# Placement of the ternary feed-forward tail and of the next row load in the second layer's software pipeline

A Trainium2 kernel in raw Bass, reviewed for correctness before it was run.

## The reference

~~~python
import numpy as np
import jax
import jax.numpy as jnp
def _softmax(x, axis=-1):
    return jax.nn.softmax(x, axis=axis)
def _gelu(x):
    return jax.nn.gelu(x, approximate=True)
def _silu(x):
    return jax.nn.silu(x)
def _sigmoid(x):
    return jax.nn.sigmoid(x)
def _layernorm(x, axis=-1, eps=1e-05):
    m = jnp.mean(x, axis=axis, keepdims=True)
    v = jnp.var(x, axis=axis, keepdims=True)
    return (x - m) / jnp.sqrt(v + eps)
def _scatter_add(tgt, idx, src, axis=0):
    return tgt.at[idx].add(src)
def _segment_sum(src, seg, n):
    return jax.ops.segment_sum(src, seg, n)
kernel_name = 'mk_seq_preln_d2_jaxref_r4_dcb6ec'
def setup_inputs(seed: int=0):
    np.random.seed(seed)
    _w = jnp.asarray
    def _L0_attn_setup():
        import jax, jax.numpy as jnp
        import numpy as np
        B, T, D, H = (4, 512, 256, 16)
        HEAD_DIM = D // H
        LOCAL_WINDOW = 128
        def _rotate_half(t):
            t1, t2 = jnp.split(t, 2, axis=-1)
            return jnp.concatenate([-t2, t1], axis=-1)
        def _apply_rope(q, k):
            Tq, d = (q.shape[2], q.shape[3])
            half = d // 2
            theta = 1.0 / 10000.0 ** (jnp.arange(half, dtype=jnp.float32) / half)
            pos = jnp.arange(Tq, dtype=jnp.float32)
            freqs = pos[:, None] * theta[None, :]
            freqs = jnp.concatenate([freqs, freqs], axis=-1)
            cos = jnp.cos(freqs)[None, None]
            sin = jnp.sin(freqs)[None, None]
            q = q * cos + _rotate_half(q) * sin
            k = k * cos + _rotate_half(k) * sin
            return (q, k)
        key = jax.random.key(seed)
        k1, k2, k3 = jax.random.split(key, 3)
        x = jax.random.normal(k1, (B, T, D), dtype=jnp.float32)
        Wqkv = jax.random.normal(k2, (D, 3 * D), dtype=jnp.float32) * 0.02
        Wout = jax.random.normal(k3, (D, D), dtype=jnp.float32) * 0.02
        return {'x': x, 'Wqkv': Wqkv, 'Wout': Wout}
    _L0_attn_in = _L0_attn_setup()
    def _L0_ffn_setup():
        import jax, jax.numpy as jnp
        import numpy as np
        D, H, N, K = (256, 512, 8, 2)
        B, S = (4, 512)
        key = jax.random.key(seed)
        ks = jax.random.split(key, 4)
        x = jax.random.normal(ks[0], (B, S, D), dtype=jnp.float32)
        Wr = jax.random.normal(ks[1], (N, D), dtype=jnp.float32) / np.sqrt(D)
        br = jnp.zeros((N,), jnp.float32)
        Wl1 = jax.random.normal(ks[2], (N, D, 2 * H), dtype=jnp.float32) / np.sqrt(D)
        bl1 = jnp.zeros((N, 2 * H), jnp.float32)
        Wl2 = jax.random.normal(ks[3], (N, H, D), dtype=jnp.float32) / np.sqrt(H)
        bl2 = jnp.zeros((N, D), jnp.float32)
        biases_N = jnp.zeros((N,), jnp.float32)
        return {'x': x, 'Wr': Wr, 'br': br, 'Wl1': Wl1, 'bl1': bl1, 'Wl2': Wl2, 'bl2': bl2, 'biases_N': biases_N}
    _L0_ffn_in = _L0_ffn_setup()
    def _L1_attn_setup():
        import jax, jax.numpy as jnp
        import numpy as np
        import math
        NUM_HEADS = 16
        DIM = 256
        DH = DIM // NUM_HEADS
        THETA = 10000.0
        SCALE_BASE = 512.0
        def _rotate_half(x):
            x = x.reshape(*x.shape[:-1], -1, 2)
            x1, x2 = (x[..., 0], x[..., 1])
            return jnp.stack((-x2, x1), axis=-1).reshape(*x1.shape[:-1], -1)
        def _xpos_rotate(q, k):
            s = q.shape[2]
            t = jnp.arange(s, dtype=jnp.float32)
            inv_freq = 1.0 / THETA ** (jnp.arange(0, DH, 2, dtype=jnp.float32) / DH)
            freqs = t[:, None] * inv_freq[None, :]
            freqs = jnp.repeat(freqs, 2, axis=-1)
            cos, sin = (jnp.cos(freqs), jnp.sin(freqs))
            base = (jnp.arange(0, DH, 2, dtype=jnp.float32) + 0.4 * DH) / (1.4 * DH)
            power = (t - s // 2) / SCALE_BASE
            scale = base[None, :] ** power[:, None]
            scale = jnp.concatenate((scale, scale), axis=-1)
            q = q * cos * scale + _rotate_half(q) * sin * scale
            inv_scale = 1.0 / scale
            k = k * cos * inv_scale + _rotate_half(k) * sin * inv_scale
            return (q, k)
        key = jax.random.key(seed)
        ks = jax.random.split(key, 5)
        b, s = (2, 512)
        w_scale = DIM ** (-0.5)
        return {'x': jax.random.normal(ks[0], (b, s, DIM), jnp.float32), 'Wq': jax.random.normal(ks[1], (DIM, DIM), jnp.float32) * w_scale, 'bq': jnp.zeros((DIM,), jnp.float32), 'Wk': jax.random.normal(ks[2], (DIM, DIM), jnp.float32) * w_scale, 'bk': jnp.zeros((DIM,), jnp.float32), 'Wv': jax.random.normal(ks[3], (DIM, DIM), jnp.float32) * w_scale, 'bv': jnp.zeros((DIM,), jnp.float32), 'Wo': jax.random.normal(ks[4], (DIM, DIM), jnp.float32) * w_scale, 'bo': jnp.zeros((DIM,), jnp.float32)}
    _L1_attn_in = _L1_attn_setup()
    def _L1_ffn_setup():
        import jax, jax.numpy as jnp
        import numpy as np
        EPS = 1e-05
        @jax.custom_vjp
        def ste_quantize(w):
            scale = jnp.maximum(jnp.mean(jnp.abs(w)), EPS)
            return jnp.clip(jnp.round(w / scale), -1.0, 1.0)
        def _ste_fwd(w):
            return (ste_quantize(w), None)
        def _ste_bwd(_, g):
            return (g,)
        ste_quantize.defvjp(_ste_fwd, _ste_bwd)
        key = jax.random.key(seed)
        k1, k2 = jax.random.split(key)
        x = jax.random.normal(k1, (8, 2048, 256), dtype=jnp.float32)
        weight = jax.random.normal(k2, (256, 256), dtype=jnp.float32) * 0.02
        return {'x': x, 'weight': weight}
    _L1_ffn_in = _L1_ffn_setup()
    _d = {'L0_attn_x': _L0_attn_in['x'], 'L0_attn_Wqkv': _L0_attn_in['Wqkv'], 'L0_attn_Wout': _L0_attn_in['Wout'], 'L0_ffn_Wr': _L0_ffn_in['Wr'], 'L0_ffn_br': _L0_ffn_in['br'], 'L0_ffn_Wl1': _L0_ffn_in['Wl1'], 'L0_ffn_bl1': _L0_ffn_in['bl1'], 'L0_ffn_Wl2': _L0_ffn_in['Wl2'], 'L0_ffn_bl2': _L0_ffn_in['bl2'], 'L0_ffn_biases_N': _L0_ffn_in['biases_N'], 'L1_attn_Wq': _L1_attn_in['Wq'], 'L1_attn_bq': _L1_attn_in['bq'], 'L1_attn_Wk': _L1_attn_in['Wk'], 'L1_attn_bk': _L1_attn_in['bk'], 'L1_attn_Wv': _L1_attn_in['Wv'], 'L1_attn_bv': _L1_attn_in['bv'], 'L1_attn_Wo': _L1_attn_in['Wo'], 'L1_attn_bo': _L1_attn_in['bo'], 'L1_ffn_weight': _L1_ffn_in['weight']}
    _x0 = _d['L0_attn_x']
    _d['L0_attn_x'] = jax.random.normal(jax.random.fold_in(jax.random.key(seed), 1), (16, 512, 256), dtype=_x0.dtype)
    del _x0
    return _d
def reference(L0_attn_x, L0_attn_Wqkv, L0_attn_Wout, L0_ffn_Wr, L0_ffn_br, L0_ffn_Wl1, L0_ffn_bl1, L0_ffn_Wl2, L0_ffn_bl2, L0_ffn_biases_N, L1_attn_Wq, L1_attn_bq, L1_attn_Wk, L1_attn_bk, L1_attn_Wv, L1_attn_bv, L1_attn_Wo, L1_attn_bo, L1_ffn_weight):
    def _L0_attn_ref(x, Wqkv, Wout):
        import jax, jax.numpy as jnp
        import numpy as np
        B, T, D, H = (4, 512, 256, 16)
        HEAD_DIM = D // H
        LOCAL_WINDOW = 128
        def _rotate_half(t):
            t1, t2 = jnp.split(t, 2, axis=-1)
            return jnp.concatenate([-t2, t1], axis=-1)
        def _apply_rope(q, k):
            Tq, d = (q.shape[2], q.shape[3])
            half = d // 2
            theta = 1.0 / 10000.0 ** (jnp.arange(half, dtype=jnp.float32) / half)
            pos = jnp.arange(Tq, dtype=jnp.float32)
            freqs = pos[:, None] * theta[None, :]
            freqs = jnp.concatenate([freqs, freqs], axis=-1)
            cos = jnp.cos(freqs)[None, None]
            sin = jnp.sin(freqs)[None, None]
            q = q * cos + _rotate_half(q) * sin
            k = k * cos + _rotate_half(k) * sin
            return (q, k)
        Bx, Tx, C = x.shape
        h, d, w = (H, HEAD_DIM, LOCAL_WINDOW)
        qkv = x @ Wqkv
        q, k, v = jnp.split(qkv, 3, axis=-1)
        q = q.reshape(Bx, Tx, h, d).transpose(0, 2, 1, 3)
        k = k.reshape(Bx, Tx, h, d).transpose(0, 2, 1, 3)
        v = v.reshape(Bx, Tx, h, d).transpose(0, 2, 1, 3)
        q, k = _apply_rope(q, k)
        idx = jnp.arange(Tx)
        dist = idx[None, :] - idx[:, None]
        allowed = (dist <= 0) & (dist >= -(w - 1))
        scores = jnp.einsum('bhqd,bhkd->bhqk', q, k) / jnp.sqrt(jnp.float32(d))
        scores = jnp.where(allowed[None, None], scores, -jnp.inf)
        weights = jax.nn.softmax(scores, axis=-1)
        out = jnp.einsum('bhqk,bhkd->bhqd', weights, v)
        out = out.transpose(0, 2, 1, 3).reshape(Bx, Tx, C)
        return out @ Wout
    def _L0_ffn_ref(x, Wr, br, Wl1, bl1, Wl2, bl2, biases_N):
        import jax, jax.numpy as jnp
        import numpy as np
        D, H, N, K = (256, 512, 8, 2)
        B, S = (4, 512)
        Bb, Ss, Dd = x.shape
        scores_BSN = jnp.einsum('bsd,nd->bsn', x, Wr) + br
        w_BSN = jax.nn.softmax(scores_BSN, axis=-1)
        _, idx_BSK = jax.lax.top_k(scores_BSN + biases_N[None, None, :], K)
        val_BSK = jnp.take_along_axis(w_BSN, idx_BSK, axis=-1)
        val_BSK = val_BSK / jnp.sum(val_BSK, axis=-1, keepdims=True)
        M = Bb * Ss
        x_MD = x.reshape(M, Dd)
        idx_MK = idx_BSK.reshape(M, K)
        val_MK = val_BSK.reshape(M, K)
        h_NM2H = jnp.einsum('md,ndh->nmh', x_MD, Wl1) + bl1[:, None, :]
        a_NMH, b_NMH = (h_NM2H[..., :H], h_NM2H[..., H:])
        y_NMD = jnp.einsum('nmh,nhd->nmd', jax.nn.silu(a_NMH) * b_NMH, Wl2) + bl2[:, None, :]
        ew_MN = jnp.zeros((M, N), x.dtype)
        ew_MN = ew_MN.at[jnp.arange(M)[:, None], idx_MK].set(val_MK)
        y_MD = jnp.einsum('mn,nmd->md', ew_MN, y_NMD)
        return y_MD.reshape(Bb, Ss, Dd)
    def _L1_attn_ref(x, Wq, bq, Wk, bk, Wv, bv, Wo, bo):
        import jax, jax.numpy as jnp
        import numpy as np
        import math
        NUM_HEADS = 16
        DIM = 256
        DH = DIM // NUM_HEADS
        THETA = 10000.0
        SCALE_BASE = 512.0
        def _rotate_half(x):
            x = x.reshape(*x.shape[:-1], -1, 2)
            x1, x2 = (x[..., 0], x[..., 1])
            return jnp.stack((-x2, x1), axis=-1).reshape(*x1.shape[:-1], -1)
        def _xpos_rotate(q, k):
            s = q.shape[2]
            t = jnp.arange(s, dtype=jnp.float32)
            inv_freq = 1.0 / THETA ** (jnp.arange(0, DH, 2, dtype=jnp.float32) / DH)
            freqs = t[:, None] * inv_freq[None, :]
            freqs = jnp.repeat(freqs, 2, axis=-1)
            cos, sin = (jnp.cos(freqs), jnp.sin(freqs))
            base = (jnp.arange(0, DH, 2, dtype=jnp.float32) + 0.4 * DH) / (1.4 * DH)
            power = (t - s // 2) / SCALE_BASE
            scale = base[None, :] ** power[:, None]
            scale = jnp.concatenate((scale, scale), axis=-1)
            q = q * cos * scale + _rotate_half(q) * sin * scale
            inv_scale = 1.0 / scale
            k = k * cos * inv_scale + _rotate_half(k) * sin * inv_scale
            return (q, k)
        b, s, _ = x.shape
        def split_heads(t):
            return t.reshape(b, s, NUM_HEADS, DH).transpose(0, 2, 1, 3)
        q_mat = split_heads(x @ Wq.T + bq)
        k_mat = split_heads(x @ Wv.T + bv)
        v_mat = split_heads(x @ Wk.T + bk)
        q_mat, k_mat = _xpos_rotate(q_mat, k_mat)
        scores = jnp.einsum('bhqd,bhkd->bhqk', q_mat, k_mat) / math.sqrt(DH * NUM_HEADS)
        causal = jnp.tril(jnp.ones((s, s), dtype=bool))
        scores = jnp.where(causal[None, None], scores, -jnp.inf)
        weights = jax.nn.softmax(scores, axis=-1)
        inter = jnp.einsum('bhqk,bhkd->bhqd', weights, v_mat)
        inter = inter.transpose(0, 2, 1, 3).reshape(b, s, DIM)
        return inter @ Wo.T + bo
    def _L1_ffn_ref(x, weight):
        import jax, jax.numpy as jnp
        import numpy as np
        EPS = 1e-05
        @jax.custom_vjp
        def ste_quantize(w):
            scale = jnp.maximum(jnp.mean(jnp.abs(w)), EPS)
            return jnp.clip(jnp.round(w / scale), -1.0, 1.0)
        def _ste_fwd(w):
            return (ste_quantize(w), None)
        def _ste_bwd(_, g):
            return (g,)
        ste_quantize.defvjp(_ste_fwd, _ste_bwd)
        w_ternary = ste_quantize(weight)
        scale = jnp.maximum(jnp.mean(jnp.abs(weight)), EPS)
        return jnp.einsum('bsi,oi->bso', x, w_ternary * scale)
    x = L0_attn_x
    x = x + _L0_attn_ref(_layernorm(x, axis=-1), L0_attn_Wqkv, L0_attn_Wout)
    x = x + _L0_ffn_ref(_layernorm(x, axis=-1), L0_ffn_Wr, L0_ffn_br, L0_ffn_Wl1, L0_ffn_bl1, L0_ffn_Wl2, L0_ffn_bl2, L0_ffn_biases_N)
    x = x + _L1_attn_ref(_layernorm(x, axis=-1), L1_attn_Wq, L1_attn_bq, L1_attn_Wk, L1_attn_bk, L1_attn_Wv, L1_attn_bv, L1_attn_Wo, L1_attn_bo)
    x = x + _L1_ffn_ref(_layernorm(x, axis=-1), L1_ffn_weight)
    return x
_drawn_inputs = setup_inputs
def setup_inputs(seed=0):
    import zlib
    import numpy as np
    out = dict(_drawn_inputs(seed))
    spreads = {'L0_ffn_br': (0.0, 0.1),
     'L0_ffn_bl1': (0.0, 0.1),
     'L0_ffn_bl2': (0.0, 0.1),
     'L0_ffn_biases_N': (0.0, 0.1),
     'L1_attn_bq': (0.0, 2.0),
     'L1_attn_bk': (0.0, 0.1),
     'L1_attn_bv': (0.0, 2.0),
     'L1_attn_bo': (0.0, 0.1)}
    factors = {}
    for name, (base, spread) in spreads.items():
        noise = np.random.default_rng([zlib.crc32(name.encode()), seed]).standard_normal(out[name].shape)
        drawn = base * np.exp(spread * noise) if base else spread * noise
        out[name] = jnp.asarray(drawn.astype(out[name].dtype))
    for name, factor in factors.items():
        out[name] = (out[name] * factor).astype(out[name].dtype)
    return out
~~~

## The kernel before

This version passed the check below.

Parts that the change does not touch are left out, as marked.

~~~python
import numpy as np
import concourse.bass as bass
from concourse import mybir
from contextlib import ExitStack
F32 = mybir.dt.float32
F32R = mybir.dt.float32r
BF16 = mybir.dt.bfloat16
I32 = mybir.dt.int32
ALU = mybir.AluOpType
ACT = mybir.ActivationFunctionType
AX = mybir.AxisListType
B, T, D = 16, 512, 256
P = 128
NT = T // P
KC = D // P
H, DH = 16, 16
HG = 4
NG = H // HG
NE, FF = 8, 512
EPS = 1e-5
WINDOW = 128
MASKED = -1e30
STORED = (((0, 3), (0, 2), (0, 1)), ((0, 1), (0, 1), (0, 1), (1, 1), (1, 1), (2, 1)))
STORED_AT = ((0, 3, 5), (0, 1, 2, 3, 4, 5))
NR = 6
VW = DH + 1
RING = 4
ROWS = NR * DH
AUG = ROWS + 2
class Seq:
    def __init__(self, pair, c):
        self.pair, self.c = pair, c
    def __add__(self, n):
        return Seq(self.pair, self.c + n)
    @property
    def slot(self):
        return self.c % 2
    def index(self):
        return self.c if self.pair is None else self.pair * 2 + self.c
    def count(self, per_seq, n=0):
        rest = self.c * per_seq + n
        return max(rest, 0) if self.pair is None else self.pair * (2 * per_seq) + rest
    def slot_count(self, per_use):
        rest = (self.c // 2 + 1) * per_use
        return max(rest, 0) if self.pair is None else self.pair * per_use + rest
def fresh(engine):
    engine.get_value_cache().nocache = True
def bank_steps(first, width):
    out = []
    for b in range(NT):
        w = width(b)
        per = 512 // w
        out += [(b, h, per, first(b), w) for h in range(0, HG, per)]
    return out
def merged(lists):
    out = []
    for items in lists:
        out += items
    return [step for _, _, step in sorted((pos, n, step) for n, (pos, step) in enumerate(out))]
def counted(order, kinds):
    return {st: n for n, st in enumerate(st for st in order if st[0] in kinds)}
held = {}
def attention(nc, name, *args):
    held["attention"] = (name,) + args
def pipeline(nc, name, x_in, x_out, w_all, w_out, tables, biases, window, scale, consts, routed, mixed, ternary_w):
    ident_d, identb_d, masks_d = consts
    if window:
        s_steps = bank_steps(lambda b: max(0, b - 1) * P, lambda b: min(2, b + 1) * P)
        t_steps = bank_steps(lambda b: b * P, lambda b: min(2, NT - b) * P)
    else:
        s_steps = bank_steps(lambda b: 0, lambda b: (b + 1) * P)
        t_steps = bank_steps(lambda b: b * P, lambda b: (NT - b) * P)
    NSG = len(s_steps)
    NS = NSG * NG
    p_width = [w for b, h, per, q0, w in t_steps if h == 0]
    NTAB = tables.shape[0]
    parts_d = nc.dram_tensor(f"{name}_parts_dram", [2, 2, NR, 2, P, T], BF16, kind="Internal").ap()
    def main_steps(i):
        units = [(g, b) for g in range(NG) for b in range(NT)]
        t_of = {b: [k for k, st in enumerate(t_steps) if st[0] == b] for b in range(NT)}
        def scores(u):
            return [(t_steps[k][2] * t_steps[k][4] + 256, ("T", i, u[0], k)) for k in t_of[u[1]]]
        timed = scores(units[0])
        for n, u in enumerate(units):
            nxt = scores(units[n + 1]) if n + 1 < len(units) else []
            timed += nxt[:1] + [(4 * p_width[u[1]], ("PV", i) + u)] + nxt[1:]
        total, at, out = sum(c for c, _ in timed), 0, []
        for c, st in timed:
            out.append(((at + c / 2) / total, st))
            at += c
        return out
    def turn(i):
        s, m, o = i + 1, i + 2, i - 1
        out = []
        if 0 <= i < B:
            out += [(0.05, ("minus", i, 1, 0)), (0.19, ("minus", i, 1, 1))]
            main = main_steps(i)
            out += main
            done = {st[2]: pos for pos, st in main if st[0] == "PV" and st[3] == NT - 1}
            for g in range(NG):
                out.append((done[g] + 0.001, ("sums", i, g)))
                if g < NG - 1:
                    out += [(done[g] + 0.035, ("flip", i, g)), (done[g] + 0.055, ("scale", i, g))]
        if 0 <= o < B:
            out += [(0.02, ("flip", o, NG - 1)), (0.04, ("scale", o, NG - 1)), (0.08, ("back", o, 0)),
                    (0.105, ("back", o, 1)), (0.13, ("out", o, 0)), (0.15, ("out", o, 1)), (0.155, ("add", o, 0)),
                    (0.175, ("add", o, 1))]
            out += [(0.185 + 0.015 * t, ("stats2", o, t)) for t in range(NT)] + [(0.235, ("aggr2", o))]
            if routed:
                out += [(0.28 + 0.02 * t, ("norm2", o, t)) for t in range(NT)]
                out += [(0.18, ("y", o)), (0.54, ("turn2", o, 0)), (0.56, ("turn2", o, 1)), (0.64, ("score", o)),
                        (0.736, ("exp2", o)), (0.842, ("place", o))]
                out += [(0.70 + 0.0142 * k, ("gates", o, k)) for k in range(20)]
            else:
                out += [(0.255 + 0.015 * t, ("norm2", o, t)) for t in range(NT)]
                out += [(0.33, ("turn2", o, 0)), (0.345, ("turn2", o, 1)), (0.39, ("last", o, 0)), (0.405, ("last", o, 1)),
                        (0.42, ("final", o, 0)), (0.435, ("final", o, 1)), (0.44, ("y", o))]
        if routed and 0 <= i - 2 < B:
            out += [(0.20 + 0.055 * k, ("scatter", i - 2, k)) for k in range(2 * NT)]
        if routed:
            for j, at in ((2 * i, 0.14), (2 * i + 1, 0.40)):
                if 0 <= j < NE * NW // WCOLS:
                    out += [(at, ("fetch", j)), (at + 0.16, ("high", j)), (at + 0.17, ("rest", j)), (at + 0.20, ("keep", j))]
            if i == B:
                out.append((0.03, ("pads",)))
        if 0 <= s < B:
            lo, hi = 0.03, 0.97
            out += [(lo + (hi - lo) * (k + 0.5) / NS, ("S", s, k // NSG, k % NSG)) for k in range(NS)]
            out += [(0.01, ("v", s)), (0.035, ("vcopy", s, 0)), (0.055, ("vcopy", s, 1)), (0.575 if mixed else 0.505, ("minus", s, 0, 0)), (0.68, ("minus", s, 0, 1))]
        for n, back in ((m, 1), (m + 1, 0)):
            if not 0 <= n < B or n == m and m and not mixed:
                continue
            if mixed:
                steps = [(0.455, ("load", n)), (1.07, ("aggr", n))]
                for t in range(NT):
                    steps += [(0.60 + 0.02 * t, ("gather", n, 0, t)), (0.76 + 0.03 * t, ("mix", n, 0, t)),
                              (0.78 + 0.03 * t, ("gather", n, 1, t)), (0.91 + 0.025 * t, ("mix", n, 1, t)),
                              (1.0 + 0.015 * t, ("stats", n, t))]
            else:
                steps = [(0.55, ("load", n)), (0.88, ("aggr", n))] + [(0.80 + 0.02 * t, ("stats", n, t)) for t in range(NT)]
            out += [(at - back, st) for at, st in steps if n == 0 and back or n and int(at) == back]
        if biases and 0 <= m < B:
            out.append((0.70, ("shift", m)))
        if biases and m == 0:
            out.append((0.22, ("bias",)))
        if mixed and s == 0:
            out.append((0.0, ("quantise",)))
        if 0 <= m < B:
            out += [(0.12 + 0.015 * t if mixed else 0.125 + 0.015 * t, ("norm", m, t)) for t in range(NT)]
            out += [(0.205, ("turn", m, 0)), (0.22, ("turn", m, 1))]
            for a in range(2):
                p = 0.265 + 0.18 * a if mixed else 0.27 + 0.13 * a
                out += [(p, ("project", m, a)), (p + 0.04, ("rope", m, a, 0)), (p + 0.065, ("rope", m, a, 1)),
                        (p + 0.15, ("part", m, a, 0)), (p + 0.21, ("part", m, a, 1)), (p + 0.27, ("store", m, a))]
            out += [(0.72 + 0.04 * g, ("stack", m, g)) for g in range(NG - 1)] + [(1.0, ("stack", m, NG - 1))]
        return out
    order = []
    for i in range(-2, B + 2):
        order += merged([turn(i)])
    bank_use = counted([st for st in order if not (st[0] in ("turn", "out", "turn2", "last") and st[2])],
                       ("v", "turn", "project", "out", "turn2", "score", "last"))
    flip_use = counted([st for st in order if st[0] != "minus" or st[3]], ("flip", "back", "minus"))
    exps_before = {st: sum(other[0] == "T" for other in order[:n]) for n, st in enumerate(order) if st[0] == "scatter"}
    ctx = ExitStack()
    with ctx:
        def sb(n, shape, dt=F32):
            return ctx.enter_context(nc.sbuf_tensor(f"{name}_{n}", shape, dt))
        semaphores = []
        def give_back():
            nc.clear_and_free_semaphores(semaphores)
            nc.all_engine_barrier()
        ctx.callback(give_back)
        def sem(n):
            semaphores.append(nc.alloc_semaphore(name=f"{name}_{n}"))
            return semaphores[-1]
        bank = [ctx.enter_context(nc.psum_tensor(f"{name}_bank{i}", [P, 512], F32)) for i in range(8)]
        WB, SB_, TB_, PVB, TRB = bank[0:2], bank[2:4], bank[4:6], bank[6], bank[7]
        wh = sb("wh", [P, KC, 3 * D], F32R)
        wl = sb("wl", [P, KC, 3 * D], F32R)
        wo = sb("wo", [P, KC, D])
        tab = sb("tab", [P, NTAB, T])
        ident = sb("ident", [P, P])
        identb = sb("identb", [P, P], BF16)
        mask = sb("mask", [P, 2, 512], BF16)
        smask = sb("smask", [P, 512], BF16)
        junk = sb("junk", [P, 2, 512], BF16)
        if biases:
            bqk = sb("bqk", [P, 4])
            boa = sb("boa", [P, D])
        power = sb("power", [P, NT])
        xt = [sb(f"xt{i}", [P, NT, D]) for i in range(RING)]
        xn = sb("xn", [P, NT, D])
        stats, stats2 = (sb(f"stats{i}", [P, NT, 6]) for i in range(2))
        mv, mv2 = (sb(f"mv{i}", [P, NT, 2]) for i in range(2))
        ve, ve2 = (sb(f"ve{i}", [P, NT]) for i in range(2))
        rstd, rstd2 = (sb(f"rstd{i}", [P, NT]) for i in range(2))
        lean, lean2 = (sb(f"lean{i}", [P, NT]) for i in range(2))
        shift, shift2 = (sb(f"shift{i}", [P, NT]) for i in range(2))
        xh = sb("xh", [P, KC, T], F32R)
        xl = sb("xl", [P, KC, T], F32R)
        rt = sb("rt", [P, 4, T])
        qk = sb("qk", [P, 2, 2, T])
        parts = sb("parts", [P, 2, 3, 2, T], BF16)
        qst = [sb(f"qst{i}", [AUG, H, T], BF16) for i in range(2)]
        kst = [sb(f"kst{i}", [AUG, H, T], BF16) for i in range(2)]
        va = [sb(f"va{i}", [P, NT, H * VW + 32 - VW]) for i in range(2)]
        nmax = sb("nmax", [P, NT, H])
        nparts = [sb(f"nparts{i}", [P, NT, 2, H // 2], BF16) for i in range(2)]
        nmt = [sb(f"nmt{i}", [H, T], BF16) for i in range(2)]
        pr = [sb(f"pr{b}", [P, HG, p_width[b]]) for b in range(NT)]
        ou = sb("ou", [P, T])
        rec = [sb(f"rec{i}", [P, NT, HG]) for i in range(2)]
        on = sb("on", [P, NT, D])
        ot = sb("ot", [P, KC, T])
        bvc = ot[:, 0, 0:KC * P].rearrange("p (c n) -> p c n", c=KC)
        bob = ot[:, 1, 0:D]
        all_ones = ot[:, 1, D:D + P]
        if routed:
            xs, wr_d, br_d, bn_d, below_d, before_d, choice, ws_d, w1_d, w2_d, starts_d, kept = routed
            gate, place, expert, taken = choice
            rn, row, tile_tab, per_expert, yrow, scattered, padded = kept
            ws = sb("ws", [P, 2, WCOLS])
            starts = sb("starts", [P, NE + NE * NE + TILES + NJ])
            base = sb("base", [P, 2, B * NT])
            below = sb("below", [P, NE, NE])
            before = sb("before", [P, P], BF16)
            ones = sb("ones", [P, P], BF16)
            numbers = sb("numbers", [P, NE])
            wr = sb("wr", [P, KC, NE])
            brb = sb("brb", [P, NE])
            bnb = sb("bnb", [P, NE])
            sc = sb("sc", [P, NT, NE])
            bs = sb("bs", [P, NT, NE])
            ex = sb("ex", [P, NT, NE])
            gt = sb("gt", [P, NT, NE, NE])
            ge = sb("ge", [P, NT, NE, NE])
            rank = sb("rank", [P, NT, NE])
            red = sb("red", [P, 4, NT])
            hot = sb("hot", [P, 2, NT, NE])
            picked = sb("picked", [P, 3, 2, NT, NE])
            weight = sb("weight", [P, 2, NT])
            spot = sb("spot", [P, 2, NT])
            who = sb("who", [P, 2, NT])
            chosen = sb("chosen", [P, NT, NE], BF16)
            pos = sb("pos", [P, NT, NE])
        if mixed:
            ys, gate_d, yrow_d = mixed
            gate = sb("gate", [P, 2, B * NT])
            yrow = sb("yrow", [P, 2, B * NT], I32)
            yg = sb("yg", [P, NT, D])
            tern = sb("tern", [P, KC, D])
            factor = sb("factor", [P, 1])
        const_loaded, ident_loaded, index_loaded, w_loaded, ones_loaded = (
            sem(n) for n in ("const_loaded", "ident_loaded", "index_loaded", "w_loaded", "ones_loaded"))
        wh_done, wl_done, fills, ones_done, set_done, bias_step, tern_step = (
            sem(n) for n in ("wh_done", "wl_done", "fills", "ones_done", "set_done", "bias_step", "tern_step"))
        w_raw = rt[:, :, :].rearrange("p n t -> p (n t)")[:, 0:KC * 3 * D].rearrange("p (c n) -> p c n", c=KC)
        loads = [(tab[:, :, :], tables.rearrange("n p t -> p n t")),
                 (identb[:, :], identb_d), (mask[:, :, :], masks_d[:, 2:4, :]),
                 (smask[:, T - 2 * P if window else T - P:T], masks_d[:, 0 if window else 1, 0:2 * P if window else P])]
        by_group = w_out.rearrange("(j p) g n -> j p g n", j=HG)
        for g in range(NG):
            loads.append((wo[g % 2 * HG * DH:(g % 2 + 1) * HG * DH, g // 2, :], by_group[:, 0:DH, g, :]))
        if routed:
            loads += [(below[:, :, :], below_d.partition_broadcast(P)), (before[:, :], before_d),
                      (wr[:, :, :], wr_d), (brb[:, :], br_d.partition_broadcast(P)),
                      (bnb[:, :], bn_d.partition_broadcast(P)), (starts[:, :], starts_d.partition_broadcast(P))]
        if mixed:
            tw, tq = on[:, 0:KC, :], on[:, KC:2 * KC, :]
            inverse, rowsum = (mv2[:, :, :].rearrange("p t n -> p (t n)")[:, n:n + 1] for n in range(2))
            loads.append((tw, ternary_w.rearrange("(c p) n -> p c n", p=P)))
        if biases:
            bq2, bv2, bo2 = biases
            loads += [(bqk[:, :], bq2), (bob, bo2.partition_broadcast(P))]
            loads += [(bvc[:, c, 0:1], bv2[c * P:(c + 1) * P].unsqueeze(1)) for c in range(KC)]
        x_loaded = [sem(f"x_loaded{i}") for i in range(RING)]
        parts_stored = [sem(f"parts_stored{i}") for i in range(2)]
        stack_loaded = [[sem(f"stack_loaded{i}{g}") for g in range(NG)] for i in range(2)]
        nmax_loaded = [[sem(f"nmax_loaded{i}{half}") for half in range(2)] for i in range(2)]
        y_stored = [sem(f"y_stored{i}") for i in range(RING)]
        stats_done, stats2_done = sem("stats_done"), sem("stats2_done")
        var_done, var2_done = sem("var_done"), sem("var2_done")
        ve_done, ve2_done = sem("ve_done"), sem("ve2_done")
        rstd_done, rstd2_done = sem("rstd_done"), sem("rstd2_done")
        shift_done, shift2_done = sem("shift_done"), sem("shift2_done")
        xn_done, xn2_done = sem("xn_done"), sem("xn2_done")
        shifted = sem("shifted")
        exped = sem("exped")
        chosen_done = sem("chosen_done")
        gates_step = sem("gates_step")
        rows_done = sem("rows_done")
        counted_rows = sem("counted_rows")
        ws_loaded, high_done, rest_done, ws_stored = (sem(n) for n in ("ws_loaded", "high_done", "rest_done", "ws_stored"))
        plan_step = sem("plan_step")
        gathered = [sem(f"gathered{t}") for t in range(NT)]
        mixed_in = sem("mixed_in")
        bank_full = [sem(f"bank_full{n}") for n in range(2)]
        bank_free = [sem(f"bank_free{n}") for n in range(2)]
        xh_done = sem("xh_done")
        xl_done = sem("xl_done")
        qk_rotated = sem("qk_rotated")
        part0_done = sem("part0_done")
        rest1_done = sem("rest1_done")
        part1_done = sem("part1_done")
        part2_done = sem("part2_done")
        s_done = sem("s_done")
        max_done = sem("max_done")
        nhigh_done = sem("nhigh_done")
        nparts_done = sem("nparts_done")
        t_done = sem("t_done")
        exp_done = sem("exp_done")
        pv_done = sem("pv_done")
        pv_copied = sem("pv_copied")
        flip_full = sem("flip_full")
        flip_free = sem("flip_free")
        rec_done = sem("rec_done")
        res_done = sem("res_done")
        block = ctx.enter_context(nc.Block())
        @block.sync
        def _(sp):
            if mixed:
                sp.dma_start(yrow[:, :, :], yrow_d).then_inc(index_loaded, 16)
                sp.dma_start(gate[:, :, :], gate_d).then_inc(index_loaded, 16)
            sp.dma_start(xt[0][:, :, :], x_in[0].rearrange("(t p) d -> p t d", p=P)).then_inc(x_loaded[0], 16)
            sp.dma_start(w_raw, w_all).then_inc(w_loaded, 16)
            sp.dma_start(ident[:, :], ident_d).then_inc(ident_loaded, 16)
            for dst, src in loads:
                sp.dma_start(dst, src).then_inc(const_loaded, 16)
            sp.wait_ge(ones_done, 1)
            for i in range(2):
                sp.dma_start(kst[i][ROWS:AUG, :, :], junk[0:2 * H, 0, :]).then_inc(ones_loaded, 16)
            for st in order:
                if st[0] == "fetch":
                    j = st[1]
# ... lines 335 to 343 left out
                elif st[0] == "pads":
                    sp.wait_ge(counted_rows, 1)
                    zeros = ws[:, 0, 0:D].unsqueeze(1).broadcast_to([P, 2 * NT, D])
                    for e in range(NE):
                        n = sp.value_load(per_expert[0:1, e:e + 1], min_val=0, max_val=(B - 1) * T)
                        sp.dma_start(xs[bass.ds(n + e * REGION, 2 * TILE), :].rearrange("(t p) d -> p t d", p=P), zeros)\
                            .then_inc(padded, 16)
                elif st[0] == "load" and st[1]:
                    m = st[1]
                    if m >= RING:
# ... lines 354 to 391 left out
        def _(pool):
# ... lines 393 to 400 left out
            for st in order:
                if st[0] == "rest":
                    j = st[1]
                    pool.wait_ge(high_done, j + 1)
                    nc.gpsimd.tensor_tensor(ws[:, 1, :].bitcast(F32R), ws[:, 1, :], ws[:, 0, :], ALU.subtract)\
                        .then_inc(rest_done, 1)
                elif st[0] == "aggr":
                    m = st[1]
                    pool.wait_ge(var_done, m + 1)
# ... lines 410 to 474 left out
        def _(act):
            act.wait_ge(w_loaded, 16)
            nc.scalar.copy(wh[:, :, :], w_raw).then_inc(wh_done, 1)
            for st in order:
# ... lines 479 to 482 left out
                elif st[0] == "norm":
                    m, t = st[1:]
                    if t == 0:
# ... lines 486 to 488 left out
                        if mixed and m >= 4:
                            act.wait_ge(bank_full[1], bank_use["turn2", m - 4, 0] + 1)
                    nc.scalar.activation(xn[:, t, :], xt[m % RING][:, t, :], ACT.Identity,
                                         bias=shift[:, t:t + 1], scale=rstd[:, t:t + 1]).then_inc(xn_done, 1)
                elif st[0] == "norm2":
                    o, t = st[1:]
                    if t == 0:
                        act.wait_ge(shift2_done, o + 1)
                        if o:
                            act.wait_ge(bank_full[1], bank_use["turn2", o - 1, 0] + 1)
                        if routed:
                            act.wait_ge(scattered[o % 2], 16 * 2 * NT * (o // 2))
# ... lines 501 to 503 left out
                    nc.scalar.activation(dst[:, t, :], xt[o % RING][:, t, :], ACT.Identity,
                                         bias=shift2[:, t:t + 1], scale=rstd2[:, t:t + 1]).then_inc(xn2_done, 1)
                elif st[0] == "turn2":
                    o, c = st[1:]
                    act.wait_ge(bank_full[c], bank_use["turn2", o, 0] + 1)
                    act.wait_ge(bank_full[1], bank_use["out", o, 0] + 1)
                    nc.scalar.copy(ot[:, c, :], WB[c][:, :]).then_inc(bank_free[c], 1)
# ... lines 511 to 571 left out
        def _(dve):
            GATES = 18
# ... lines 574 to 589 left out
            for st in order:
# ... lines 591 to 616 left out
                elif st[0] == "stats":
# ... lines 618 to 622 left out
                    nc.vector.bn_stats(stats[:, t, :], xt[m % RING][:, t, :]).then_inc(stats_done, 1)
                elif st[0] == "aggr":
                    m = st[1]
                    dve.wait_ge(stats_done, NT * (m + 1))
# ... lines 627 to 647 left out
                elif st[0] == "aggr2":
# ... lines 649 to 653 left out
                    last.then_inc(var2_done, 1)
                elif st[0] == "final":
                    o, n = st[1:]
                    dve.wait_ge(bank_full[n], bank_use["last", o, 0] + 1)
# ... lines 658 to 892 left out
        def _(pe):
# ... lines 894 to 903 left out
            for st in order:
# ... lines 905 to 913 left out
                elif st[0] == "turn":
# ... lines 915 to 920 left out
                    last.then_inc(bank_full[c], 1)
                elif st[0] == "turn2":
                    o, c = st[1:]
                    pe.wait_ge(xn2_done, NT * (o + 1))
                    pe.wait_ge(bank_free[c], bank_use["turn2", o, 0])
                    src = rn[o % 2] if routed else xn
                    for t in range(NT):
# ... lines 928 to 949 left out
                elif st[0] == "last":
# ... lines 951 to 954 left out
                    if n == 0:
                        pe.wait_ge(bank_free[1], bank_use["turn2", o, 0] + 1)
                    for t in range(2 * n, 2 * n + 2):
                        for c in range(KC):
# ... lines 959 to 1066 left out
TILE = T
REGION = B * T + TILE
TILES = (2 * B * T + NE * (TILE - 1)) // TILE
FC = FF // P
NJ = B * T // TILE
NW = KC * 2 * FF + FC * D
WCOLS = 2 * FF
# ... lines 1074 to 1085 left out
def experts(nc, xs, ys, w1_d, b1_d, w2_d, b2_d, starts_d, ident_d, choice, yrow):
    gate, place, expert, taken = choice
    gate_d = nc.dram_tensor("gate_dram", [P, 2, B * NT], F32, kind="Internal").ap()
    yrow_d = nc.dram_tensor("yrow_dram", [P, 2, B * NT], I32, kind="Internal").ap()
    ws_d = nc.dram_tensor("ws_dram", [NE, P, 2, NW], F32, kind="Internal").ap()
    held["choice"] = (gate_d, yrow_d)
    ctx = ExitStack()
    with ctx:
        def sb(n, shape, dt=F32):
            return ctx.enter_context(nc.sbuf_tensor(f"e_{n}", shape, dt))
        def sem(n):
            return ctx.enter_context(nc.semaphore(f"e_{n}"))
# ... lines 1098 to 1105 left out
        bank = [ctx.enter_context(nc.psum_tensor(f"e_bank{i}", [P, 512], F32)) for i in range(8)]
        AB, BB, YB, TB = bank[0:2], bank[2:4], bank[4:6], bank[6:8]
# ... lines 1108 to 1141 left out
        with nc.Block() as block:
            @block.sync
            def _(sp):
# ... lines 1145 to 1166 left out
                def step(s, m):
                    fresh(sp)
                    if m and s:
                        after = m + 1
                        final = isinstance(after.index(), int) and after.index() == TILES
                        e = expert_of(m)
                        r = None if final else row_of(after)
                        weights_of(m, e, None if final else lambda: rows_of(after, r))
                    elif m:
                        e, r0, r1 = expert_of(m), row_of(m), row_of(m + 1)
# ... lines 1177 to 1327 left out
def masks():
# ... lines 1329 to 1331 left out
    return np.stack([np.tile(m, (1, 512 // m.shape[1])) for m in (
# ... lines 1333 to 1336 left out
def kernel(**inputs):
# ... lines 1338 to 1371 left out
    d = {k: nc.dram_tensor(f"in_{k}", v.shape, mybir.dt.from_np(v.dtype), kind="ExternalInput").ap()
         for k, v in arrays.items()}
    out = nc.dram_tensor("out", [B, T, D], F32, kind="ExternalOutput").ap()
    x1, x2, x3 = (nc.dram_tensor(n, [B, T, D], F32, kind="Internal").ap() for n in ("x1", "x2", "x3"))
    consts = (d["ident"], d["identb"], d["masks"])
    attention(nc, "a0", d["x"], x1, d["w0"], d["wo0"], d["tab0"], None, True, DH ** -0.5, consts)
    xs = nc.dram_tensor("xs", [NE * REGION, D], F32, kind="Internal").ap()
    ys = nc.dram_tensor("ys", [TILES * TILE, D], F32, kind="Internal").ap()
    with ExitStack() as ctx:
        gate, place, expert = (ctx.enter_context(nc.sbuf_tensor(n, [P, 2, B * NT], F32))
                               for n in ("gate", "place", "expert"))
        taken = ctx.enter_context(nc.sbuf_tensor("taken", [P, NE], F32))
        yrow = ctx.enter_context(nc.sbuf_tensor("yrow", [P, 2, B * NT], I32))
# ... lines 1385 to 1394 left out
~~~

## The change

The second layer's pipeline interleaves five sequences by giving each step a fractional position in a turn and sorting. This version moves the feed-forward tail of sequence `o` (`turn2`, `last`, `final`, `y`) 0.025 later, so that PE and ACT have more time between `norm2` and the transposes. The load that reuses the same `xt` ring slot moves by the same amount, so it stays behind the store. The arithmetic does not change.

~~~diff
--- before.py
+++ after.py
@@ -112,10 +112,10 @@
                         (0.736, ("exp2", o)), (0.842, ("place", o))]
                 out += [(0.70 + 0.0142 * k, ("gates", o, k)) for k in range(20)]
             else:
                 out += [(0.255 + 0.015 * t, ("norm2", o, t)) for t in range(NT)]
-                out += [(0.33, ("turn2", o, 0)), (0.345, ("turn2", o, 1)), (0.39, ("last", o, 0)), (0.405, ("last", o, 1)),
-                        (0.42, ("final", o, 0)), (0.435, ("final", o, 1)), (0.44, ("y", o))]
+                out += [(0.355, ("turn2", o, 0)), (0.37, ("turn2", o, 1)), (0.415, ("last", o, 0)), (0.43, ("last", o, 1)),
+                        (0.445, ("final", o, 0)), (0.46, ("final", o, 1)), (0.465, ("y", o))]
         if routed and 0 <= i - 2 < B:
             out += [(0.20 + 0.055 * k, ("scatter", i - 2, k)) for k in range(2 * NT)]
         if routed:
             for j, at in ((2 * i, 0.14), (2 * i + 1, 0.40)):
@@ -130,9 +130,9 @@
         for n, back in ((m, 1), (m + 1, 0)):
             if not 0 <= n < B or n == m and m and not mixed:
                 continue
             if mixed:
-                steps = [(0.455, ("load", n)), (1.07, ("aggr", n))]
+                steps = [(0.48, ("load", n)), (1.07, ("aggr", n))]
                 for t in range(NT):
                     steps += [(0.60 + 0.02 * t, ("gather", n, 0, t)), (0.76 + 0.03 * t, ("mix", n, 0, t)),
                               (0.78 + 0.03 * t, ("gather", n, 1, t)), (0.91 + 0.025 * t, ("mix", n, 1, t)),
                               (1.0 + 0.015 * t, ("stats", n, t))]
~~~

## The check

The check is the build for the chip, then a run in the instruction-level simulator with its race detector on. The run must end, and the outputs must be finite and agree with the reference within bounds. The ways it can end:

A. it passes
B. a data race: two accesses to the same memory (SBUF, PSUM or DRAM) that nothing orders, a PSUM bank conflict among them
C. a semaphore race: a wait that different increments can meet, or an increment or clear that is not ordered with a wait and can change what the wait sees
D. deadlock or hang: instructions wait on each other for ever, whether the build finds the cycle, the simulator stops, or the run times out
E. NaN or inf turns up in an output or on the way
F. wrong values: finite, but they differ from the reference by more than the check allows
G. a read of memory that was never written or still holds another tile's data, or an access out of bounds
H. the build refuses the kernel: no space, an operand or instruction that the hardware rules do not allow, or a check of the builder such as low-precision accumulation
I. the chip stops the program with an error

## The review, before the run

Only the schedule changes, and only for the pipeline with `routed` empty and `mixed` set. Each engine walks `order` in sequence, so a wait is safe when it refers to a step earlier in `order`. A wait on a later step is safe only if the engine that owes the increment can reach it without the waiter.

**Work banks `WB` (least trust).** `v`, `out`, `turn`, `project`, `turn2` and `last` share `WB = bank[0:2]`. `bank_use` numbers the uses in order, and each use takes and releases both banks. `project` therefore needs the release of the use before it on `bank_free[0]` and `bank_free[1]`.

In a steady turn the uses are now `v` 0.01, `out` 0.13, `turn` 0.205, `project a=0` 0.265, `turn2` 0.355, `last` 0.415/0.43, `project a=1` 0.265 + 0.18 = 0.445. The banks of `last` are drained by `final`, which runs in the DVE block: `dve.wait_ge(bank_full[n], bank_use["last", o, 0] + 1)`.
- Before the change, `final` stood at 0.42 and 0.435, both ahead of `project` at 0.445.
- Now it stands at 0.445 and 0.46, so the release of bank 1 comes after `project` in the order.

That is harmless only if DVE can reach `final o 1` without any PE work queued behind `project`. The S positions decide it. Without a window, `s_steps` has 1 + 2 + 4 + 4 = 11 entries, so `NS` = 44. Step k sits at 0.03 + 0.94(k + 0.5)/44. Here k = 18 gives 0.4252, k = 19 gives 0.4466 and k = 20 gives 0.4680. Step 19 falls between 0.445 and 0.46.
- PE order: `last o 1`, `project m 1`, `S` 19.
- DVE order: `final o 0`, row maximum of `S` 19, `final o 1`.

PE stops in `project` until `final o 1` frees bank 1. DVE stops at the maximum of `S` 19, whose scores PE would produce only after `project`. The second bank in `SB_` does not help, because DVE needs the scores of step 19 itself.

The first turn with all three parties is i = 1 (o = 0, s = 2, m = 3). Earlier turns use 3 + 4 + 4 = 11 bank uses, numbered 0 to 10. Then `v` is 11, `out` 12, `turn` 13, `project(3,0)` 14, `turn2` 15, `last` 16 and `project(3,1)` 17. PE needs `bank_free[1]` at 17 and it stays at 16. DVE waits for the 108th score step (2·44 + 20) and PE has issued 107.

Two links are in lines left out. One is the wait of `project` on both banks, which reuse of the banks requires. The other is DVE taking the maximum at the `S` step itself. The scores are in PSUM, which the Trainium skill's PSUM page closes to GpSimd and DMA, and the order has no separate maximum step. A lagged maximum would be the only escape.

**Checked and found safe.**
- `turn2` at 0.355 follows both `rope m 0` steps (0.305, 0.33), so its banks are released earlier in the order.
- `ot`: the ACT copy waits on `bank_use["out", o, 0] + 1`, and `last` waits on `bank_free[1]` for `turn2`. Both are earlier steps.
- `xn`: `norm` of the next turn waits on `bank_use["turn2", m - 4, 0] + 1`, which is the previous turn's `turn2`.
- `xt` ring: `load` of m + 1 = o + 4 reuses the slot of `o`. `y` at 0.465 precedes `load` at 0.48 on the sync queue.
- `load` at 0.48 still precedes the first `mix` at 0.76.
- The counts come from `order` itself, so totals stay consistent.
- Shapes, dtypes, allocation and numerics are untouched.
- The first layer takes the `routed` branch and is unchanged.

Because the waits are intact, a bad order of the moved steps is likely to show as a stall rather than a race or wrong data.

Chances: A 8%, B 2%, C 1%, D 86%, E 0.5%, F 1%, G 0.5%, H 0.5%, I 0.5%.

Forecast: D.

## The result

The version deadlocked.

~~~text
DeadlockException: Deadlock detected!
simulate(): machine quiescent with 47 timeline(s) still parked — deadlock:
  core 0 I-17749: parked on SemWait { wait: SyncWait { sync_type: semaphore, id: 189, ant_name: Some("a1_bank_free1"), wait_mode: sem_ge_imm, wait_value: Some(17), wait_reg: None }, receive_overhead_ns: 0 }
  core 0 I-18456: parked on SemWait { wait: SyncWait { sync_type: semaphore, id: 195, ant_name: Some("a1_part1_done"), wait_mode: sem_ge_imm, wait_value: Some(7), wait_reg: None }, receive_overhead_ns: 35 }
  core 0 I-18458: parked on DeviceAcquire { device: Engine { engine: Pool, component: WAIT_STAGE }, role: OTHER, parts: DeviceParts { mask: 65535, mode: 0 } }
  core 0 I-19573: parked on SemWait { wait: SyncWait { sync_type: semaphore, id: 201, ant_name: Some("a1_t_done"), wait_mode: sem_ge_imm, wait_value: Some(65), wait_reg: None }, receive_overhead_ns: 8 }
  core 0 I-19575: parked on DeviceAcquire { device: Engine { engine: Activation, component: WAIT_STAGE }, role: OTHER, parts: DeviceParts { mask: 65535, mode: 0 } }
  core 0 I-22505: parked on SemWait { wait: SyncWait { sync_type: semaphore, id: 197, ant_name: Some("a1_s_done"), wait_mode: sem_ge_imm, wait_value: Some(108), wait_reg: None }, receive_overhead_ns: 7 }
  core 0 I-22507: parked on DeviceAcquire { device: Engine { engine: DVE, component: WAIT_STAGE }, role: OTHER, parts: DeviceParts { mask: 65535, mode: 0 } }
  core 0 I-22509: parked on DeviceAcquire { device: Engine { engine: DVE, component: WAIT_STAGE }, role: OTHER, parts: DeviceParts { mask: 65535, mode: 0 } }
  core 0 I-22511: parked on DeviceAcquire { device: Engine { engine: DVE, component: WAIT_STAGE }, role: OTHER, parts: DeviceParts { mask: 65535, mode: 0 } }
  core 0 I-26156: parked on DeviceAcquire { device: Engine { engine: PE, component: WAIT_STAGE }, role: OTHER, parts: DeviceParts { mask: 65535, mode: 0 } }
  core 0 I-26156: parked on SemWait { wait: SyncWait { sync_type: semaphore, id: 189, ant_name: Some("a1_bank_free1"), wait_mode: sem_ge_imm, wait_value: Some(17), wait_reg: None }, receive_overhead_ns: 29 }
  core 0 I-26157: parked on DeviceAcquire { device: Engine { engine: PE, component: WAIT_STAGE }, role: OTHER, parts: DeviceParts { mask: 65535, mode: 0 } }
  core 0 I-26158: parked on DeviceAcquire { device: Engine { engine: PE, component: WAIT_STAGE }, role: OTHER, parts: DeviceParts { mask: 65535, mode: 0 } }
  core 0 I-26159: parked on DeviceAcquire { device: Engine { engine: PE, component: WAIT_STAGE }, role: OTHER, parts: DeviceParts { mask: 65535, mode: 0 } }
[cut]
~~~

## The repair

A later version passed the same check. Against the failing version:

~~~diff
--- before.py
+++ after.py
@@ -107,20 +107,20 @@
                     (0.175, ("add", o, 1))]
             out += [(0.185 + 0.015 * t, ("stats2", o, t)) for t in range(NT)] + [(0.235, ("aggr2", o))]
             if routed:
                 out += [(0.28 + 0.02 * t, ("norm2", o, t)) for t in range(NT)]
                 out += [(0.18, ("y", o)), (0.54, ("turn2", o, 0)), (0.56, ("turn2", o, 1)), (0.64, ("score", o)),
                         (0.736, ("exp2", o)), (0.842, ("place", o))]
                 out += [(0.70 + 0.0142 * k, ("gates", o, k)) for k in range(20)]
             else:
                 out += [(0.255 + 0.015 * t, ("norm2", o, t)) for t in range(NT)]
-                out += [(0.355, ("turn2", o, 0)), (0.37, ("turn2", o, 1)), (0.415, ("last", o, 0)), (0.43, ("last", o, 1)),
-                        (0.445, ("final", o, 0)), (0.46, ("final", o, 1)), (0.465, ("y", o))]
+                out += [(0.355, ("turn2", o, 0)), (0.37, ("turn2", o, 1)), (0.41, ("last", o, 0)), (0.42, ("last", o, 1)),
+                        (0.435, ("final", o, 0)), (0.445, ("final", o, 1)), (0.45, ("y", o))]
         if routed and 0 <= i - 2 < B:
             out += [(0.20 + 0.055 * k, ("scatter", i - 2, k)) for k in range(2 * NT)]
         if routed:
             for j, at in ((2 * i, 0.14), (2 * i + 1, 0.40)):
                 if 0 <= j < NE * NW // WCOLS:
                     out += [(at, ("fetch", j)), (at + 0.16, ("high", j)), (at + 0.17, ("rest", j)), (at + 0.20, ("keep", j))]
             if i == B:
                 out.append((0.03, ("pads",)))
         if 0 <= s < B:
@@ -143,22 +143,22 @@
             out.append((0.70, ("shift", m)))
         if biases and m == 0:
             out.append((0.22, ("bias",)))
         if mixed and s == 0:
             out.append((0.0, ("quantise",)))
         if 0 <= m < B:
             out += [(0.12 + 0.015 * t if mixed else 0.125 + 0.015 * t, ("norm", m, t)) for t in range(NT)]
             out += [(0.205, ("turn", m, 0)), (0.22, ("turn", m, 1))]
             for a in range(2):
-                p = 0.265 + 0.18 * a if mixed else 0.27 + 0.13 * a
+                p = 0.265 + 0.19 * a if mixed else 0.27 + 0.13 * a
                 out += [(p, ("project", m, a)), (p + 0.04, ("rope", m, a, 0)), (p + 0.065, ("rope", m, a, 1)),
                         (p + 0.15, ("part", m, a, 0)), (p + 0.21, ("part", m, a, 1)), (p + 0.27, ("store", m, a))]
-            out += [(0.72 + 0.04 * g, ("stack", m, g)) for g in range(NG - 1)] + [(1.0, ("stack", m, NG - 1))]
+            out += [(0.735 + 0.04 * g, ("stack", m, g)) for g in range(NG - 1)] + [(1.0, ("stack", m, NG - 1))]
         return out
     order = []
     for i in range(-2, B + 2):
         order += merged([turn(i)])
     bank_use = counted([st for st in order if not (st[0] in ("turn", "out", "turn2", "last") and st[2])],
                        ("v", "turn", "project", "out", "turn2", "score", "last"))
     flip_use = counted([st for st in order if st[0] != "minus" or st[3]], ("flip", "back", "minus"))
     exps_before = {st: sum(other[0] == "T" for other in order[:n]) for n, st in enumerate(order) if st[0] == "scatter"}
     ctx = ExitStack()
~~~

## Which parts matter

Each of these was run through the same check:

- only the part of the repair at lines 116 to 117 (from `out += [(0.355, ("turn2", o, 0)), (0.37, ("turn2", o, 1)), (0.415, ("l`) of the failing version: passed the check
- only the part of the repair at lines 152 to 155 (from `p = 0.265 + 0.18 * a if mixed else 0.27 + 0.13 * a`) of the failing version: passed the check

## Why

The changed `final` line causes it, together with the position of the second `project`. The new line reads `(0.445, ("final", o, 0)), (0.46, ("final", o, 1))`, while `p = 0.265 + 0.18 * a if mixed else 0.27 + 0.13 * a` still puts `project` with a = 1 at 0.445. Score step k of the next sequence sits at 0.03 + 0.94(k + 0.5)/44, so k = 19 falls at 0.4466, between `project` and `final o 1`.

The tool's numbers place the stop in turn i = 1, where o = 0, s = 2 and m = 3. Turns −2, −1 and 0 take 3 + 4 + 4 = 11 bank uses, numbered 0 to 10. Turn 1 then has `v` 11, `out` 12, `turn` 13, `project(3,0)` 14, `turn2` 15, `last` 16 and `project(3,1)` 17.

In code order:
- PE: `last(0,1)`, then `project(3,1)`, then score step 19 of sequence 2.
- DVE: `final(0,0)`, then its work on score step 19, then `final(0,1)`.

PE stands in `project(3,1)` and needs the release of bank 1 by `final(0,1)`: `a1_bank_free1` at 17. That release lies later on DVE. DVE stands at score step 19 and needs `a1_s_done` at 108, which is 2·44 + 20. PE would raise it only after `project(3,1)`, so it stays at 107. Neither can move.

The Activation wait on `a1_t_done` 65 fits the cycle: 65 = 44 + 21 is a step of sequence 1 that PE has not issued. The other wait on `a1_bank_free1` 17 fits the sync queue's `y`, which follows `final`; its lines are left out. The Pool wait on `a1_part1_done` is not traced here.

The repair has two parts, and each passed alone.
- Lines 116 to 117 move `final` to 0.435 and 0.445. Score step 18 is at 0.4252, so no score step stands between the last `final` and `project`. With `project` at 0.445, the two are equal on paper. Either order works, since DVE meets no score step on the way.
- Lines 152 to 155 move `project` with a = 1 to 0.455. Now PE issues step 19 before `project`, DVE gets past it, and reaches `final o 1` at 0.46 before step 20 at 0.468. `project` still precedes `final o 1` here, yet the run passed. So the inversion alone is not the fault; the score step caught between them is.

Both are cures, because each breaks the cycle and keeps the waits. Either one is enough, and the two together add distance.

The new `stack` position, 0.735, was run only with the `project` move. That move puts `store` for a = 1 at 0.455 + 0.27 = 0.725, past the old `stack` at 0.72. Part one passed without it, so the cure of the original fault does not need it. Whether the `project` move would pass without it was not run. The small shifts of `last` and `y` were not run apart from that of `final`.

## On a chip

The chip would very likely hang as well; no chip run is shown. The cycle consists of semaphore waits on DVE, whose queue is in order, and on PE, whose matmuls stay in program order, and the Trainium skill's page "Debugging Trainium Hangs" names an unsatisfiable set of semaphore waits as a usual cause of a kernel hang. The run would end in a timeout, not in wrong data.

## The review in hindsight

The review was right, and the tool confirmed its two numbers, `a1_bank_free1` 17 and `a1_s_done` 108. What decided it was placing the unchanged score steps among the moved ones: "Step 19 falls between 0.445 and 0.46." Noticing only that `final` had passed `project` would not have been enough, since one half of the repair keeps that inversion and passes.

It also marked the two links that rest on lines left out: the wait of `project` on bank 1 and the DVE work done at the score step itself. The tool shows PE parked on the first and DVE parked on `a1_s_done`, so both assumptions held. There is no real flaw in the argument.

## What to carry to other kernels

When a step that frees a shared bank is moved in a merged schedule, list its new neighbours on every engine, the unchanged ones included. An engine may wait for a step later in the order only if the engine that owes the release meets nothing before it that needs the waiter's later work, directly or through another engine. Work out the positions of evenly spaced steps as numbers, because here a window of 0.015 held exactly one score step. Counts taken from the order itself stay consistent and do not reveal such a cycle.
